# A change to a kernel

A Trainium2 kernel in raw Bass. Each change is traced through the code before it is run; then its result is given, and at the end why.

## The inputs

From the reference program:

~~~python
kernel_name = 'mk_seq_postln_d2_jaxref_r8_8be355'
~~~

The reference program's inputs, by name, type and shape:

~~~text
L0_attn_x: float32 [16, 256, 128]
L0_attn_Wqkv: float32 [128, 384]
L0_attn_Wo: float32 [128, 128]
L0_attn_bo: float32 [128]
L0_ffn_router_weight: float32 [128, 8]
L0_ffn_gate_up_proj: float32 [8, 128, 256]
L0_ffn_gate_up_proj_bias: float32 [8, 256]
L0_ffn_down_proj: float32 [8, 128, 128]
L0_ffn_down_proj_bias: float32 [8, 128]
L1_attn_Wq: float32 [256, 128]
L1_attn_Wk: float32 [256, 128]
L1_attn_Wv: float32 [128, 128]
L1_attn_Wo: float32 [128, 128]
L1_ffn_gate_w: float32 [8, 128]
L1_ffn_ln_gamma: float32 [128]
L1_ffn_ln_beta: float32 [128]
L1_ffn_fc1s: float32 [8, 512, 128]
L1_ffn_b1s: float32 [8, 512]
L1_ffn_fc2s: float32 [8, 128, 512]
L1_ffn_b2s: float32 [8, 128]
~~~

## The kernel

This version passes the check below. Parts that the changes do not touch are left out, as marked.

~~~python
from contextlib import ExitStack
import concourse.bass as bass
from concourse import mybir
F32 = mybir.dt.float32
BF16 = mybir.dt.bfloat16
ALU = mybir.AluOpType
ACT = mybir.ActivationFunctionType
I32 = mybir.dt.int32
U16 = mybir.dt.uint16
AX_X = mybir.AxisListType.X
P = 128
NB, T, C = 16, 256, 128
NTOK = NB * T
NTILE = NTOK // P
H, HD = 16, 8
HV = HD + 1
VW = 32
F1 = 4 * C
W1 = 2 * F1 + 4 + C
CH = 512
NCH = NTOK // CH
FD = 16
E = 8
ALPHA, LIMIT = 1.702, 7.0
CAP = NTOK // E
# ... lines 26 to 31 stand in the diff
NPART = 3
BUFS1, AHEAD1 = 4, 2
NLOAD1 = 6
PART_ORDER = ((0, 1, 2), (2, 1, 0))
# ... lines 36 to 39 left out
UH = 8
NU = NB * H // UH
EPS = 1e-5
RSQRT_SEED = 0x5F3759DF
BIG = 1e30
QROWS = 7
SROWS = 6 * HD + QROWS + 3
BUFS = 8
LEAD = 3
# ... lines 49 to 51 left out
def after(eng, sem, n):
    if isinstance(n, int) and n <= 0:
        return
    eng.wait_ge(sem, n)
class Semaphores:
    def __init__(self, nc):
# ... lines 58 to 63 stand in the diff
    def __exit__(self, *exc):
        if exc[0] is None:
            self.nc.clear_and_free_semaphores(self.taken)
            self.nc.all_engine_barrier()
# ... lines 68 to 71 left out
def layer0_attention(nc, io, xn, norm, consts):
    scratch = [nc.dram_tensor(f"scratch0_{n}", [NCH, NSTORE, P, CH], BF16, kind="Internal").ap() for n in "qk"]
    with ExitStack() as keep:
        v_all = keep.enter_context(nc.sbuf_tensor("v_all0", [P, NTILE, H, HV], F32))
        wo = keep.enter_context(nc.sbuf_tensor("wo0", [P, P], F32))
        bo = keep.enter_context(nc.sbuf_tensor("bo0", [P, 1, C], F32))
        stacks = [keep.enter_context(nc.sbuf_tensor(f"{n}st0", [P, BUFS, 4, T], BF16)) for n in "qk"]
        project_layer0(nc, io, scratch, stacks, v_all, wo, bo, xn, consts)
        attend_softmax(nc, io, stacks, scratch, v_all, xn, norm, consts, wo, bo)
# ... lines 81 to 92 left out
        def sb(name, shape, dt=F32):
            return ctx.enter_context(nc.sbuf_tensor(name, shape, dt))
        def ps(name, shape, dt=F32):
            return ctx.enter_context(nc.psum_tensor(name, shape, dt))
        phase = consts["semaphores"]
        def sem(name):
            return phase.take(name)
        ident, ident_bf = consts["ident"], consts["ident_bf"]
# ... lines 101 to 103 left out
        wqk = sb("wqk", [P, 4, P])
        wv = sb("wv", [P, P])
# ... lines 106 to 109 left out
        resid = sb("resid", [P, 2, CH])
        parts = sb("parts", [P, 4, 3, CH], BF16)
        ps_b = [ps(f"ps_b{i}", [P, 1024]) for i in range(2)]
        ps_a = [ps(f"ps_a{i}", [P, 512]) for i in range(2)]
        ps_qk = [[ps_b[j][:, 512 * i:512 * i + 512] for i in range(2)] for j in range(2)]
        ps_v = ps_a[0]
# ... lines 116 to 126 left out
        s_proj = sem("qk_projected")
        s_rot = sem("qk_psum_read")
        s_rope = sem("qk_roped")
        s_hi = sem("hi_done")
        s_r1 = sem("residual_done")
        s_mid = sem("mid_done")
        s_lo = sem("lo_done")
        s_store = [sem(f"parts_stored{i}") for i in range(4)]
        s_vp = sem("v_projected")
        s_vc = sem("v_copied")
# ... lines 137 to 239 left out
                def chunk(k, u):
                    c = 2 * k + u
                    for j in range(2):
                        n = 2 * c + j
                        act.wait_ge(s_rope, n + 1)
                        after(act, s_store[2 * u + j], 32 * k)
                        nc.scalar.activation(parts[:, 2 * u + j, MID_HI_LO[0], :], roped[:, j, :], ACT.Copy).then_inc(s_hi, 1)
                    for j in range(2):
                        act.wait_ge(s_r1, 2 * c + j + 1)
                        nc.scalar.activation(parts[:, 2 * u + j, MID_HI_LO[1], :], resid[:, j, :], ACT.Copy).then_inc(s_mid, 1)
                    act.wait_ge(s_vp, c + 1)
                    nc.scalar.activation(v_all[:, bass.ds(4 * c, 4), :, 0:HD],
                                         ps_v[:, :].rearrange("p (t h d) -> p t h d", t=4, h=H), ACT.Copy).then_inc(s_vc, 1)
# ... lines 253 to 259 left out
                def chunk(k, u):
                    for j in range(2):
                        n = 4 * k + 2 * u + j
                        pool.wait_ge(s_hi, n + 1)
                        after(pool, s_mid, n - 1)
                        after(pool, s_lo, n - 1)
                        nc.gpsimd.tensor_tensor(resid[:, j, :], roped[:, j, :], parts[:, 2 * u + j, MID_HI_LO[0], :], ALU.subtract)\
                            .then_inc(s_r1, 1)
                    for j in range(2):
                        pool.wait_ge(s_mid, 4 * k + 2 * u + j + 1)
                        nc.gpsimd.tensor_tensor(parts[:, 2 * u + j, MID_HI_LO[2], :], resid[:, j, :],
                                                parts[:, 2 * u + j, MID_HI_LO[1], :],
                                                ALU.subtract).then_inc(s_lo, 1)
# ... lines 273 to 281 left out
def expert_layer0(nc, xn, stats, norm, norm_out, consts):
    ident, ident_bf = consts["ident"], consts["ident_bf"]
    with ExitStack() as ctx:
        def sb(name, shape, dt=F32):
            return ctx.enter_context(nc.sbuf_tensor(f"m0_{name}", shape, dt))
        def ps(name, shape, dt=F32):
            return ctx.enter_context(nc.psum_tensor(f"m0_{name}", shape, dt))
        phase = consts["semaphores"]
        def sem(name):
            return phase.take(f"m0_{name}")
# ... lines 292 to 303 left out
        shift = sb("shift", [P, NTILE])
# ... lines 305 to 317 left out
        ps_d, ps_r = ps("ps_d", [P, CH]), ps("ps_r", [P, CH])
# ... lines 319 to 322 left out
        s_bd = sem("down_bias_split")
        s_x1 = sem("tile_normalised")
# ... lines 325 to 330 stand in the diff
        s_lc = sem("logit_rows_copied")
        s_lt = sem("logits_transposed")
# ... lines 333 to 354 left out
        with nc.Block() as block:
# ... lines 356 to 456 left out
            def _(ve):
                done = [0]
                def step(ins):
                    done[0] += 1
                    ins.then_inc(s_rt, 1)
                    ve.wait_ge(s_rt, done[0])
                def normalise(c):
                    for t in range(4 * c, 4 * c + 2):
                        nc.vector.tensor_scalar(xn[:, t, :], xn[:, t, :], stats[:, t, 0:1], norm.rstd[:, t:t + 1],
                                                ALU.subtract, ALU.mult).then_inc(s_x1, 1)
# ... lines 467 to 529 left out
                def add_residual(c):
                    ve.wait_ge(s_dn, E * c + E)
                    nc.vector.tensor_tensor(xn[:, 4 * c:4 * c + 4, :], ps_sum[c % 2][:, :].rearrange("p (t c) -> p t c", t=4),
                                            xn[:, 4 * c:4 * c + 4, :], ALU.add).then_inc(s_y, 1)
# ... lines 534 to 536 left out
                        nc.vector.bn_stats(bns[:, t, :], xn[:, t, :]).then_inc(s_bn, 1)
                def merge_rows(c):
# ... lines 539 to 550 stand in the diff
                normalise(4)
                pick_second(0)
                normalise(5)
# ... lines 554 to 564 left out
                for n in range(1, E * NCH):
# ... lines 566 to 578 left out
                    if e == 4 and c > 0:
# ... lines 580 to 594 stand in the diff
                    act_e.wait_ge(s_xp, c + 1)
                    nc.scalar.activation(x1T[:, c * CH:(c + 1) * CH], ps_w[c % 2][:, :], ACT.Copy).then_inc(s_xT, 1)
                def copy_scores(c):
                    act_e.wait_ge(s_lg, c + 1)
                    after(act_e, s_lt, c - 1)
                    nc.scalar.activation(lgT[:, c % 2, :], ps_d[:, 0:P], ACT.Copy).then_inc(s_lc, 1)
                def runner_up(group):
                    h = slice(4 * groups[group][0], 4 * groups[group][1])
                    act_e.wait_ge(s_ro, group + 1)
                    nc.scalar.activation(rs[4][:, h, :], rs[4][:, h, :], ACT.Exp).then_inc(s_ra, 1)
                def copy_weights(c):
                    act_e.wait_ge(s_wtp, c + 1)
# ... lines 607 to 609 left out
                    nc.scalar.activation(wTp[0:32, c % 2, :], ps_sum[c % 2][0:32, 0:CH // 2].bitcast(BF16), ACT.Copy).then_inc(s_wT, 1)
                def take_gate(n):
                    act_e.wait_ge(s_g, n + 1)
                    after(act_e, s_gc, n - 1)
                    nc.scalar.activation(gate[:, n % 2, :], ps_g[n % 2][:, :], ACT.Identity, bias=bgu[:, n % E, 0:1]).then_inc(s_gb, 1)
                def take_up(n):
                    act_e.wait_ge(s_u, n + 1)
                    after(act_e, s_ucl, n - 1)
                    nc.scalar.activation(up[:, n % 2, :], ps_u[n % 2][:, :], ACT.Identity, bias=bup[:, n % E:n % E + 1]).then_inc(s_uc, 1)
                def tanh(n):
# ... lines 620 to 626 stand in the diff
                normalise(4)
                copy_x(1)
                copy_scores(0)
                normalise(5)
                copy_x(2)
# ... lines 632 to 636 left out
                act_e.wait_ge(s_bup, 1)
# ... lines 638 to 661 left out
            def _(pool):
                def product(n):
                    after(pool, s_gl, n - 1)
                    pool.wait_ge(s_gc, n + 1)
                    pool.wait_ge(s_ucl, n + 1)
# ... lines 667 to 672 stand in the diff
                        nc.gpsimd.memset(wtp[:, :, :], 0.0).then_inc(s_wz, 1)
# ... lines 674 to 676 left out
                nc.gpsimd.tensor_tensor(bdr[:, 0, :], bd[:, :], bdp[:, 0, :], ALU.subtract).then_inc(s_bd, 1)
# ... lines 678 to 680 left out
                nc.gpsimd.tensor_tensor(bdr[:, 1, :], bdr[:, 0, :], bdp[:, 1, :], ALU.subtract).then_inc(s_bd, 1)
# ... lines 682 to 685 left out
def layer1_attention(nc, io, xn, stats, norm, norm_out, consts):
    scratch = [nc.dram_tensor(f"scratch1_{n}", [NCH, NPART, 2 * P, CH], BF16, kind="Internal").ap() for n in "qk"]
    with ExitStack() as keep:
        v_all = keep.enter_context(nc.sbuf_tensor("v_all1", [P, NTILE, H, HV], F32))
# ... lines 690 to 695 stand in the diff
    for name in names:
        st, sc = stacks["qk".index(name)], scratch["qk".index(name)]
        src = sc[u // 4, :, :, :].rearrange("s (d h) t -> (s d) h t", h=H)[:, h0:h0 + UH, t0:t0 + T]
        for s0, part, n in SLOT_RUNS[name]:
            sp.dma_start(st[FD * s0:FD * (s0 + n), u % BUFS1, :, :],
                         src[FD * part:FD * (part + n), :, :]).then_inc(done, 16)
def project_layer1(nc, stacks, scratch, v_all, xn, stats, norm, consts):
    ident = consts["ident"]
    with ExitStack() as ctx:
        def sb(name, shape, dt=F32):
            return ctx.enter_context(nc.sbuf_tensor(f"p1_{name}", shape, dt))
        def ps(name, shape, dt=F32):
            return ctx.enter_context(nc.psum_tensor(f"p1_{name}", shape, dt))
        phase = consts["semaphores"]
# ... lines 710 to 725 stand in the diff
        s_hi = sem("hi_done")
        s_r1 = sem("residual_done")
        s_mid = sem("mid_done")
        s_lo = sem("lo_done")
        s_store = [sem(f"parts_stored{i}") for i in range(8)]
# ... lines 731 to 736 stand in the diff
                for c in range(NCH):
                    for i in range(4):
                        n = 4 * (c % 2) + i
                        sp.wait_ge(s_lo, 4 * c + i + 1)
                        half = P * (i % 2)
                        dst = scratch[i // 2][c, :, half:half + P, :].rearrange("s p t -> p s t")
                        sp.dma_start(dst, parts[:, n, :, :]).then_inc(s_store[n], 16)
                    if c == 2:
                        for n in range(4):
                            sp.wait_ge(s_store[n], 16)
                    if 2 <= c < 2 + 2 * AHEAD1:
                        load_slot(sp, (c - 2) // 2, stacks, scratch, s_first, "qk"[c % 2])
                for n in range(8):
                    sp.wait_ge(s_store[n], 16 * (NCH // 2))
# ... lines 751 to 874 stand in the diff
        def sb(name, shape, dt=F32):
            return ctx.enter_context(nc.sbuf_tensor(f"c_{name}", shape, dt))
        def ps(name, shape):
            return ctx.enter_context(nc.psum_tensor(f"c_{name}", shape, F32))
        phase = consts["semaphores"]
        def sem(name):
            return phase.take(f"c_{name}")
# ... lines 882 to 891 left out
        level, base = sb("level", [P, 4]), sb("base", [P, 4])
        flag = sb("flag", [P, 3])
        reached, thr, need, before_sel = [sb(n, [P, 1]) for n in ("reached", "thr", "need", "before_sel")]
        before = sb("before", [P, 2])
        ones = sb("ones", [P, T])
        more, equal, order, sel, rank, place = [sb(n, [P, T]) for n in ("more", "equal", "order", "sel", "rank", "place")]
        passed = sb("passed", [P, 2, CAP], BF16)
        whole, part = sb("whole", [P, T], I32), sb("part", [P, T], I32)
        low, high = sb("low", [P, T], BF16), sb("high", [P, T], BF16)
        hot_a = sb("hot_a", [P, NT, SLOTA, E], BF16)
        hot_b = sb("hot_b", [P, SLOTB, T], BF16)
        owned = sb("owned", [P, SLOTB, E])
# ... lines 904 to 913 left out
        vx, vt, rstd, shift = [sb(n, [P, NT]) for n in ("vx", "vt", "rstd", "shift")]
        ps_x = [ps(f"ps_x{i}", [P, CH]) for i in range(2)]
        ps_s = ps("ps_s", [P, CH])
        ps_c = ps("ps_c", [P, CH])
        ps_t = ps("ps_t", [P, CH])
        ps_l = ps("ps_l", [P, CH])
        ps_i = ps("ps_i", [P, CH])
        ps_y, ps_h, ps_o = ps_x[0], (ps_x[1], ps_s), (ps_t, ps_l)
# ... lines 922 to 927 stand in the diff
        s_th = sem("tanh_done")
# ... lines 929 to 946 left out
        s_hot = sem("onehots_ready")
# ... lines 948 to 963 left out
        s_ag = sem("row_stats_merged")
        s_inv = [sem(f"spread_inverted{i}") for i in range(2)]
        s_sh = sem("shift_ready")
# ... lines 967 to 978 left out
        with nc.Block() as block:
# ... lines 980 to 1004 left out
            def _(pe):
                def turn(c):
                    pe.wait_ge(s_x3, 3 * c + 3)
                    pe.wait_ge(s_x3p, c + 1)
                    after(pe, s_xT, c - 1)
                    for t in range(4):
                        last = nc.tensor.transpose(ps_x[c % 2][:, t * P:(t + 1) * P], xn[:, 4 * c + t, :], ident[:, :])
                    last.then_inc(s_xp, 1)
# ... lines 1013 to 1037 left out
                for half in range(2):
                    last = nc.tensor.transpose(ps_t[:, T + half * P:T + half * P + P], place[:, half * P:half * P + P], ident[:, :])
                last.then_inc(s_ptp, 1)
                pe.wait_ge(s_pass, 2)
                for k in range(4):
# ... lines 1043 to 1054 stand in the diff
                    last = nc.tensor.matmul(ps_i[SLOTB * a:SLOTB * a + SLOTB, 0:4 * E], rows[:, :], sel4[:, a, :].bitcast(BF16),
                                            start=False, stop=True, skip_group_check=True)
                last.then_inc(s_ix, 1)
                def transpose(e):
                    pe.wait_ge(s_y[e % YBUFS], 64 * (e // YBUFS) + 64)
                    after(pe, s_yT, e)
                    for a in range(4):
                        last = nc.tensor.transpose(ps_y[:, a * P:(a + 1) * P], y[:, e % YBUFS, a, 0:C], ident[:, :])
                    last.then_inc(s_yp, 1)
# ... lines 1064 to 1091 left out
            def _(ve):
                v, done = nc.vector, [0]
                def step(ins):
                    done[0] += 1
                    ins.then_inc(s_st, 1)
                    ve.wait_ge(s_st, done[0])
# ... lines 1098 to 1103 stand in the diff
                step(v.tensor_tensor(var3[:, :], norm.rstd[:, :], norm.rstd[:, :], ALU.mult))
                v.tensor_tensor(var3[:, :], var3[:, :], stats[:, :, 1], ALU.mult).then_inc(s_v3, 1)
                ve.wait_ge(s_v3, 1)
                invert_root(nc, ve, s_yr, var3[:, :], yx[:, :], yt[:, :], yr[:, :])
                step(v.memset(ones[:, :], 1.0))
                ve.wait_ge(s_th, 1)
                v.tensor_scalar(score[:, :], tanh[:, :], 1.0, 0.5, ALU.add, ALU.mult).then_inc(s_score, 1)
# ... lines 1111 to 1143 left out
                v.scalar_tensor_tensor(place[:, :], rank[:, :], -(NTOK + 1.0), sel[:, :], ALU.add, ALU.mult).then_inc(s_place, 1)
                for half in range(2):
                    v.tensor_scalar(passed[:, half, :], slot[:, :], rank[:, half * P + P - 1:half * P + P], None, ALU.is_ge).then_inc(s_pass, 1)
                ve.wait_ge(s_ptp, 1)
                step(v.tensor_scalar(whole[:, :], ps_t[:, T:2 * T], float(NTOK), None, ALU.add))
                step(v.tensor_scalar(part[:, :], whole[:, :], SLOTB - 1, None, ALU.bitwise_and))
                v.tensor_tensor(high[:, :], whole[:, :], part[:, :], ALU.subtract).then_inc(s_st, 1)
                done[0] += 1
                step(v.tensor_copy(low[:, :], part[:, :]))
                for i in range(SLOTA):
# ... lines 1154 to 1163 stand in the diff
                v.tensor_copy(idx[:, :, :], ps_i[:, 0:4 * E].rearrange("p (k e) -> p k e", k=4)).then_inc(s_end, 1)
                def scale(e):
# ... lines 1166 to 1168 left out
                    nc.vector.tensor_copy(kept[:, u, :, :], y[:, e % YBUFS, :, C + e:C + e + 1]).then_inc(s_kp, 1)
                    after(ve, s_h, 4 * (e - 1))
                    nc.vector.tensor_scalar(yT[:, u, :], ps_y[:, :], gb[:, 0:1], gb[:, 1:2], ALU.mult, ALU.add).then_inc(s_yT, 1)
# ... lines 1172 to 1195 left out
                def invert(group):
                    h = slice(quarter * groups[group][0], quarter * groups[group][1])
                    ve.wait_ge(s_ag, h.stop)
                    invert_root(nc, ve, s_inv[group], ostats[:, h, 1], vx[:, h], vt[:, h], rstd[:, h])
                    nc.vector.scalar_tensor_tensor(shift[:, h], ostats[:, h, 0], -1.0, rstd[:, h], ALU.mult, ALU.mult).then_inc(s_sh, 1)
# ... lines 1201 to 1210 left out
            def _(act):
# ... lines 1212 to 1235 left out
                for i in range(4):
                    act.wait_ge(s_sh, 1 if i < groups[0][1] else 2)
                    for t in tiles(1, i):
                        nc.scalar.activation(xn[:, t, :], xn[:, t, :], ACT.Identity, scale=rstd[:, t:t + 1],
                                             bias=shift[:, t:t + 1]).then_inc(s_na, 1)
            @block.gpsimd
# ... lines 1242 to 1247 stand in the diff
                pool.wait_ge(s_x3, 3 * NCH)
                pool.wait_ge(s_x3p, NCH)
                for t in range(1, NT, 2):
                    nc.gpsimd.tensor_scalar(yn[:, t, 0:C], xn[:, t, :], yr[:, t:t + 1], None, ALU.mult).then_inc(s_ynp, 1)
                def gather(e, parts=range(4)):
# ... lines 1253 to 1282 left out
                for i in range(4):
                    pool.wait_ge(s_sh, 1 if i < groups[0][1] else 2)
                    pool.wait_ge(s_in[i], 16)
                    for t in tiles(2, i):
# ... lines 1287 to 1304 stand in the diff
    ident, ident_bf, tri4 = consts["ident"], consts["ident_bf"], consts["tri4"]
    qst, kst = stacks
    with ExitStack() as ctx:
        def sb(name, shape, dt=F32):
            return ctx.enter_context(nc.sbuf_tensor(f"a0_{name}", shape, dt))
        def ps(name, shape, dt=F32):
            return ctx.enter_context(nc.psum_tensor(f"a0_{name}", shape, dt))
        phase = consts["semaphores"]
        def sem(name):
            return phase.take(f"a0_{name}")
# ... lines 1315 to 1326 left out
        ps_x = ps("ps_x", [P, 512])
# ... lines 1328 to 1362 left out
        with nc.Block() as block:
# ... lines 1364 to 1531 left out
            def _(ve):
# ... lines 1533 to 1543 left out
                def normalise(n):
                    src = ps_y[:, 0:2 * P].rearrange("p (q h d) -> p q h d", q=2, h=UH)
                    h0 = UH * (n % 2)
                    ve.wait_ge(s_tp, n + 1)
                    after(ve, s_on, n)
                    nc.vector.reciprocal(rden[:, :, :, :], src[:, :, :, HD:HV]).then_inc(s_rd, 1)
                    ve.wait_ge(s_rd, n + 1)
                    if n % 2 == 0:
                        after(ve, s_aT, n // 2)
                    nc.vector.tensor_tensor(att[:, :, h0:h0 + UH, :], src[:, :, :, 0:HD],
                                            rden[:, :, :, :].to_broadcast([P, 2, UH, HD]), ALU.mult).then_inc(s_on, 1)
# ... lines 1555 to 1567 left out
                for u in range(-LEAD, NU + 2):
# ... lines 1569 to 1575 left out
                        merge_rows(b - 1)
                    if 0 <= u - 1 < NU:
# ... lines 1578 to 1585 stand in the diff
                    r = 3 * u + j
                    act.wait_ge(s_b, r + 1)
# ... lines 1588 to 1590 left out
                def copy_max(w):
                    act.wait_ge(s_mT, w + 1)
                    nc.scalar.activation(mT[:, w % 2, :], ps_y[0:48, 0:64].bitcast(BF16), ACT.Copy).then_inc(s_mTc, 1)
                def copy_out(n):
                    act.wait_ge(s_pv, n + 1)
                    after(act, s_tp, n - 1)
                    nc.scalar.activation(outT[:, n % 2, :], ps_x[:, 0:T], ACT.Copy).then_inc(s_ev, 1)
# ... lines 1598 to 1666 left out
def attend_taylor(nc, stacks, scratch, v_all, xn, norm, consts, wo):
    depth = 6 * FD
    scale = FD ** -0.5
    ident, upper = consts["ident"], consts["upper"]
    qst, kst = stacks
    with ExitStack() as ctx:
        def sb(name, shape, dt=F32):
            return ctx.enter_context(nc.sbuf_tensor(f"a1_{name}", shape, dt))
        def ps(name, shape, dt=F32):
            return ctx.enter_context(nc.psum_tensor(f"a1_{name}", shape, dt))
        phase = consts["semaphores"]
        def sem(name):
            return phase.take(f"a1_{name}")
# ... lines 1680 to 1691 left out
        ps_x = [ps(f"ps_x{i}", [P, 512]) for i in range(2)]
# ... lines 1693 to 1711 left out
        s_aTc = sem("attention_rows_copied")
        s_o = sem("output_projected")
        s_y = sem("residual_added")
        s_bn = sem("row_stats_taken")
        with nc.Block() as block:
            @block.sync
            def _(sp):
                for u in range(AHEAD1, NU):
# ... lines 1720 to 1722 left out
            def _(pe):
# ... lines 1724 to 1806 left out
            def _(ve):
# ... lines 1808 to 1820 left out
                def normalise(u):
                    src = ps_y[:, 0:2 * P].rearrange("p (q h d) -> p q h d", q=2, h=UH)
                    h0 = UH * (u % 2)
                    ve.wait_ge(s_tp, u + 1)
                    nc.vector.tensor_tensor(den[:, :, :, :], src[:, :, :, HD:HV], seen_n[:, :, :, :].to_broadcast([P, 2, UH, 1]), ALU.add).then_inc(s_de, 1)
                    ve.wait_ge(s_pre, u // 2 + 1)
                    nc.vector.tensor_tensor(num[:, :, :, :], src[:, :, :, 0:HD], pre[:, (u // 2) % 2, :, h0:h0 + UH, :], ALU.add).then_inc(s_num, 1)
                    ve.wait_ge(s_de, u + 1)
                    after(ve, s_on, u)
                    nc.vector.reciprocal(rden[:, :, :, :], den[:, :, :, :]).then_inc(s_rd, 1)
                    ve.wait_ge(s_rd, u + 1)
                    ve.wait_ge(s_num, u + 1)
                    if u % 2 == 0:
                        after(ve, s_aT, u // 2)
                    nc.vector.tensor_tensor(att[:, :, h0:h0 + UH, :], num[:, :, :, :],
                                            rden[:, :, :, :].to_broadcast([P, 2, UH, HD]), ALU.mult).then_inc(s_on, 1)
# ... lines 1837 to 1854 left out
                for u in range(1, NU + 2):
# ... lines 1856 to 1860 left out
                    if u - 1 < NU:
                        copy_out(u - 1)
                    if u - 1 < NU:
                        normalise(u - 1)
                    if b is not None:
                        add_residual(b)
# ... lines 1867 to 1874 stand in the diff
                    act.wait_ge(s_b, r + 1)
# ... lines 1876 to 1878 left out
            def _(pool):
# ... lines 1880 to 1889 left out
                def take_v(b):
# ... lines 1891 to 1893 left out
                    for m in range(2):
                        ins = nc.gpsimd.tensor_copy(dst[:, :, 48 * m:48 * m + HV], src[:, :, m, :])
# ... lines 1896 to 1904 left out
def program(nc, io):
    with ExitStack() as ctx:
        def sb(name, shape, dt=F32):
            return ctx.enter_context(nc.sbuf_tensor(name, shape, dt))
        xn = sb("xn", [P, NTILE, C])
        stats = sb("stats", [P, NTILE, 2])
        consts = {"ident": sb("ident", [P, P]), "ident_bf": sb("ident_bf", [P, P], BF16),
                  "tri4": sb("tri4", [P, 4, P], BF16), "upper": sb("upper", [P, P]), "ones_sq": sb("ones_sq", [P, P])}
        consts["later"] = {
            "wr": sb("wr", [P, 32]), "sel": sb("sel", [P, E, P], U16), "desc": sb("desc", [P, E]), "bgu": sb("bgu", [P, E, 2]),
            "wgu": sb("wgu", [P, E, 2, P]), "wd0": sb("wd", [P, E, C]), "bd0": sb("bd", [P, C]),
            "wqk1": sb("wqk1", [P, 4, P]), "wv1": sb("wv1", [P, P]), "wo1": sb("wo1", [P, P]), "gb1": sb("gb1", [P, 2]),
            "wgp": sb("wgp", [P, 4, 32]), "table": sb("table", [P, 4 * ROUNDS]), "same": sb("same", [P, P], U16),
# ... lines 1918 to 1929 stand in the diff
    import numpy as np
# ... lines 1931 to 1935 left out
    half = HD // 2
# ... lines 1937 to 1946 left out
    wqk = np.stack([wqkv[:, dh], wqkv[:, dh_swap], wqkv[:, P + dh], wqkv[:, P + dh_swap]], axis=1)
# ... lines 1948 to 1955 left out
    own = block_of[None, :] == np.arange(QROWS)[:, None]
# ... lines 1957 to 1964 left out
    for part in range(3):
# ... lines 1966 to 2005 left out
    arrays, io = {}, {}
# ... lines 2007 to 2009 left out
        io[name] = nc.dram_tensor(f"in_{name}", v.shape, _mybir.dt.from_np(v.dtype), kind="ExternalInput").ap()
# ... lines 2011 to 2014 left out
~~~

## The check

Each version is built for the chip and then run in the instruction-level simulator with its race detector on. The run must end, and the outputs must be finite and agree with the reference within bounds. A version can fail by a data race, a semaphore race, a deadlock, NaN or inf, wrong values, a read of memory that it has not written, or a refusal by the build. The simulator fills memory that was never written with NaN and refuses most reads of bytes that still belong to an earlier tile. The race detector takes semaphore waits and drains, with what follows from them, as order. Queue order serves between TensorE's matmuls and transposes, except in the row-tile case below; on another engine it does not order a compute instruction's write after an earlier compute instruction's read, whatever the distance. It also counts as data races, when nothing orders them, two engines on one PSUM bank and 32-partition quadrant, reads included; two matmuls from different row tiles of one tiling mode into one bank and quadrant; and two Pool instructions in which different Q7 cores both read or both write the same 16 partitions, the cores being counted from each operand's start partition. A wait on an engine's compute instruction covers its earlier compute instructions. Most reads of SBUF or PSUM bytes last written under another tensor's name are refused, padding included.

## Change 1, to the kernel above

~~~diff
--- before.py
+++ after.py
@@ -26,6 +26,7 @@
 ROUNDS = 13
 SLOTA, SLOTB = 16, 32
 YBUFS = 3
+HOT_PARTS = ((0, 10), (10, SLOTB))
 OUT_SPLIT = ((0, 5, 3), (0, 5, 3), (4, 2, 2), (4, 3, 1))
 ROW = C + E
 DEN_EPS = 1e-12
@@ -58,6 +59,8 @@
         self.nc, self.taken = nc, []
     def __enter__(self):
         return self
+    def release(self):
+        self.nc.clear_and_free_semaphores(self.taken)
     def take(self, name):
         self.taken.append(self.nc.alloc_semaphore(name))
         return self.taken[-1]
@@ -325,6 +328,7 @@
         s_x1a = sem("tile_normalised_by_act")
         s_x1p = sem("tile_normalised_by_pool")
         s_sh = sem("shift_ready")
+        s_inv = sem("spread_inverted")
         s_xp = sem("x_transposed")
         s_xT = sem("x_rows_copied")
         s_lg = sem("logit_rows_ready")
@@ -539,12 +543,16 @@
                     ve.wait_ge(s_bn, 4 * c + 4)
                     for t in range(4 * c, 4 * c + 4):
                         norm_out.merge(bns, t)
+                def make_shift(h):
+                    nc.vector.scalar_tensor_tensor(shift[:, h], stats[:, h, 0], -1.0, norm.rstd[:, h], ALU.mult, ALU.mult).then_inc(s_sh, 1)
                 normalise(0)
-                nc.vector.scalar_tensor_tensor(shift[:, :], stats[:, :, 0], -1.0, norm.rstd[:, :], ALU.mult, ALU.mult).then_inc(s_sh, 1)
+                make_shift(slice(0, norm.early))
                 normalise(1)
                 nc.vector.tensor_scalar(bup[:, :], bgu[:, :, 1], 1.0, None, ALU.add).then_inc(s_bup, 1)
                 normalise(2)
                 normalise(3)
+                norm.invert_rest(ve, s_inv)
+                make_shift(slice(norm.early, NTILE))
                 keep_logits(0)
                 keep_logits(1)
                 pick_first(0)
@@ -580,15 +588,19 @@
                         row_stats(c - 1)
                     if e == 6 and c > 0:
                         merge_rows(c - 1)
+                    if n == E * (NCH - 1):
+                        norm_out.seed_early(ve)
+                    if E * (NCH - 1) < n <= E * (NCH - 1) + 3:
+                        norm_out.refine_early(ve, n - E * (NCH - 1) - 1)
                 weigh(E * NCH - 1)
                 add_residual(NCH - 1)
                 row_stats(NCH - 1)
                 merge_rows(NCH - 1)
-                norm_out.invert(ve)
             @block.scalar
             def _(act_e):
                 def normalise(c):
                     t = 4 * c + 2
+                    act_e.wait_ge(s_sh, 1 if t < norm.early else 2)
                     nc.scalar.activation(xn[:, t, :], xn[:, t, :], ACT.Identity, scale=norm.rstd[:, t:t + 1],
                                          bias=shift[:, t:t + 1]).then_inc(s_x1a, 1)
                 def copy_x(c):
@@ -620,7 +632,6 @@
                     act_e.wait_ge(s_gc, n + 1)
                     after(act_e, s_gl, n - 1)
                     nc.scalar.activation(th[:, n % 2, :], gatec[:, n % 2, :], ACT.Tanh, scale=ALPHA / 2).then_inc(s_th, 1)
-                act_e.wait_ge(s_sh, 1)
                 for c in range(4):
                     normalise(c)
                 copy_x(0)
@@ -667,6 +678,7 @@
                     nc.gpsimd.tensor_tensor(prod[:, n % 2, :], upc[:, n % 2, :], gatec[:, n % 2, :], ALU.mult).then_inc(s_pr, 1)
                 for c in range(NCH):
                     t = 4 * c + 3
+                    after(pool, s_inv, 12 if t >= norm.early else 0)
                     nc.gpsimd.tensor_scalar(xn[:, t, :], xn[:, t, :], stats[:, t, 0:1], norm.rstd[:, t:t + 1],
                                             ALU.subtract, ALU.mult).then_inc(s_x1p, 1)
                     if c == 3:
@@ -690,6 +702,7 @@
         stacks = [keep.enter_context(nc.sbuf_tensor(f"{n}st1", [P, BUFS1, UH, T], BF16)) for n in "qk"]
         wo = consts["later"]["wo1"]
         project_layer1(nc, stacks, scratch, v_all, xn, stats, norm, consts)
+        consts["layer0"].release()
         attend_taylor(nc, stacks, scratch, v_all, xn, norm_out, consts, wo)
 def load_slot(sp, u, stacks, scratch, done, names="qk"):
     h0, t0 = UH * (u % 2), T * ((u // 2) % 2)
@@ -710,16 +723,16 @@
         def sem(name):
             return phase.take(f"p1_{name}")
         wqk, wv = consts["later"]["wqk1"], consts["later"]["wv1"]
-        x2 = sb("x2", [P, 2, 4, C])
         x2T = sb("x2T", [P, 2, CH])
-        resid = sb("resid", [P, 2, CH])
+        resid = sb("resid", [P, 4, CH])
         parts = sb("parts", [P, 8, 3, CH], BF16)
         ps_qk = [ps(f"ps_qk{i}", [P, CH]) for i in range(4)]
         ps_x = [ps(f"ps_x{i}", [P, CH]) for i in range(2)]
         ps_v = ps("ps_v", [P, CH])
         s_ones = sem("ones_set")
+        s_inv = sem("spread_inverted")
         s_x2 = sem("tile_normalised")
-        s_back = sem("x2_kept")
+        s_x2p = sem("tile_normalised_by_pool")
         s_xp = sem("x_transposed")
         s_xT = sem("x_rows_copied")
         s_proj = sem("qk_projected")
@@ -731,6 +744,8 @@
         s_first = sem("first_stacks_loaded")
         s_vp = sem("v_projected")
         s_vc = sem("v_copied")
+        def part(c, i, level):
+            return parts[:, 4 * (c % 2) + i, PART_ORDER[i // 2][level], :]
         with nc.Block() as block:
             @block.sync
             def _(sp):
@@ -751,124 +766,120 @@
                 sp.wait_ge(s_first, 16 * AHEAD1 * NLOAD1)
             @block.tensor
             def _(pe):
-                def turn(c, u):
-                    pe.wait_ge(s_x2, 4 * c + 4)
+                def turn(c):
+                    pe.wait_ge(s_x2, 3 * c + 3)
+                    pe.wait_ge(s_x2p, c + 1)
                     after(pe, s_xT, c - 1)
                     for t in range(4):
-                        last = nc.tensor.transpose(ps_x[u][:, t * P:(t + 1) * P], x2[:, u, t, :], ident[:, :])
+                        last = nc.tensor.transpose(ps_x[c % 2][:, t * P:(t + 1) * P], xn[:, 4 * c + t, :], ident[:, :])
                     last.then_inc(s_xp, 1)
-                def chunk(c, u, more=True):
-                    if more:
-                        turn(c + 1, 1 - u)
+                turn(0)
+                for c in range(NCH):
+                    if c + 1 < NCH:
+                        turn(c + 1)
                     pe.wait_ge(s_xT, c + 1)
                     for i in range(4):
                         after(pe, s_r1, 4 * c + i - 3)
-                        nc.tensor.matmul(ps_qk[i][:, :], wqk[:, i, :], x2T[:, u, :], start=True, stop=True).then_inc(s_proj, 1)
+                        nc.tensor.matmul(ps_qk[i][:, :], wqk[:, i, :], x2T[:, c % 2, :], start=True, stop=True).then_inc(s_proj, 1)
                     after(pe, s_vc, c)
                     for t in range(4):
-                        last = nc.tensor.matmul(ps_v[:, t * P:(t + 1) * P], x2T[:, u, t * P:(t + 1) * P], wv[:, :],
+                        last = nc.tensor.matmul(ps_v[:, t * P:(t + 1) * P], x2T[:, c % 2, t * P:(t + 1) * P], wv[:, :],
                                                 start=True, stop=True)
                     last.then_inc(s_vp, 1)
-                turn(0, 0)
-                for u in range(2):
-                    chunk(u, u)
-                with pe.Fori(1, NCH // 2 - 1) as k:
-                    for u in range(2):
-                        chunk(2 * k + u, u)
-                chunk(NCH - 2, 0)
-                chunk(NCH - 1, 1, more=False)
             @block.vector
             def _(ve):
-                nc.vector.memset(v_all[:, :, :, HD:HV], 1.0).then_inc(s_ones, 1)
-                def normalise(c, u):
-                    after(ve, s_xp, c - 1)
-                    after(ve, s_back, c - 1)
-                    for t in range(4):
-                        nc.vector.tensor_scalar(x2[:, u, t, :], xn[:, bass.ds(4 * c + t, 1), :],
-                                                stats[:, bass.ds(4 * c + t, 1), 0:1], norm.rstd[:, bass.ds(4 * c + t, 1)],
+                def normalise(c):
+                    for t in range(4 * c, 4 * c + 3):
+                        nc.vector.tensor_scalar(xn[:, t, :], xn[:, t, :], stats[:, t, 0:1], norm.rstd[:, t:t + 1],
                                                 ALU.subtract, ALU.mult).then_inc(s_x2, 1)
-                    ve.wait_ge(s_x2, 4 * c + 4)
-                    nc.vector.tensor_scalar(xn[:, bass.ds(4 * c, 4), :], x2[:, u, :, :], 1.0, None, ALU.mult).then_inc(s_back, 1)
-                def residuals(c, u):
-                    for i in range(4):
-                        n = 4 * c + i
-                        ve.wait_ge(s_hi, n + 1)
-                        after(ve, s_lo, n - 1)
-                        nc.vector.tensor_tensor(resid[:, i % 2, :], ps_qk[i][:, :], parts[:, 4 * u + i, PART_ORDER[i // 2][0], :],
-                                                ALU.subtract).then_inc(s_r1, 1)
-                for u in range(2):
-                    normalise(u, u)
-                for u in range(2):
-                    normalise(2 + u, u)
-                    residuals(u, u)
-                with ve.Fori(2, NCH // 2) as k:
-                    for u in range(2):
-                        normalise(2 * k + u, u)
-                        residuals(2 * k + u - 2, u)
-                for u in range(2):
-                    residuals(NCH - 2 + u, u)
+                def residual(c, i):
+                    n = 4 * c + i
+                    ve.wait_ge(s_hi, n + 1)
+                    after(ve, s_lo, n - 3)
+                    nc.vector.tensor_tensor(resid[:, i, :], ps_qk[i][:, :], part(c, i, 0), ALU.subtract).then_inc(s_r1, 1)
+                normalise(0)
+                normalise(1)
+                norm.invert_rest(ve, s_inv)
+                for c in range(NCH):
+                    residual(c, 0)
+                    residual(c, 1)
+                    if c + 2 < NCH:
+                        normalise(c + 2)
+                    residual(c, 2)
+                    residual(c, 3)
+                    ve.wait_ge(s_vp, c + 1)
+                    ve.wait_ge(s_ones, 1)
+                    nc.vector.tensor_copy(v_all[:, 4 * c:4 * c + 4, :, 0:HD],
+                                          ps_v[:, :].rearrange("p (t h d) -> p t h d", t=4, h=H)).then_inc(s_vc, 1)
             @block.scalar
             def _(act):
-                act.wait_ge(s_ones, 1)
-                def copy_x(c, u):
+                def copy_x(c):
                     act.wait_ge(s_xp, c + 1)
                     after(act, s_vp, c - 1)
-                    nc.scalar.activation(x2T[:, u, :], ps_x[u][:, :], ACT.Copy).then_inc(s_xT, 1)
-                def chunk(c, k, u, more=True):
-                    for i in range(5):
-                        n = 4 * c + i
-                        if i < 4:
-                            act.wait_ge(s_proj, n + 1)
-                            after(act, s_store[4 * u + i], 16 * k)
-                            nc.scalar.activation(parts[:, 4 * u + i, PART_ORDER[i // 2][0], :], ps_qk[i][:, :], ACT.Copy).then_inc(s_hi, 1)
-                        if i == 1 and more:
-                            copy_x(c + 1, 1 - u)
-                        if i > 0:
-                            act.wait_ge(s_r1, n)
-                            nc.scalar.activation(parts[:, 4 * u + i - 1, PART_ORDER[(i - 1) // 2][1], :],
-                                                 resid[:, (i - 1) % 2, :], ACT.Copy).then_inc(s_mid, 1)
-                    act.wait_ge(s_vp, c + 1)
-                    nc.scalar.activation(v_all[:, bass.ds(4 * c, 4), :, 0:HD],
-                                         ps_v[:, :].rearrange("p (t h d) -> p t h d", t=4, h=H), ACT.Copy).then_inc(s_vc, 1)
-                copy_x(0, 0)
-                for u in range(2):
-                    chunk(u, 0, u)
-                with act.Fori(1, NCH // 2 - 1) as k:
-                    for u in range(2):
-                        chunk(2 * k + u, k, u)
-                for u in range(2):
-                    chunk(NCH - 2 + u, NCH // 2 - 1, u, more=u == 0)
+                    nc.scalar.activation(x2T[:, c % 2, :], ps_x[c % 2][:, :], ACT.Copy).then_inc(s_xT, 1)
+                def hi(c, i):
+                    act.wait_ge(s_proj, 4 * c + i + 1)
+                    after(act, s_store[4 * (c % 2) + i], 16 * (c // 2))
+                    nc.scalar.activation(part(c, i, 0), ps_qk[i][:, :], ACT.Copy).then_inc(s_hi, 1)
+                def mid(c, i):
+                    act.wait_ge(s_r1, 4 * c + i + 1)
+                    nc.scalar.activation(part(c, i, 1), resid[:, i, :], ACT.Copy).then_inc(s_mid, 1)
+                copy_x(0)
+                for c in range(NCH):
+                    hi(c, 0)
+                    hi(c, 1)
+                    mid(c, 0)
+                    if c + 1 < NCH:
+                        copy_x(c + 1)
+                    hi(c, 2)
+                    mid(c, 1)
+                    hi(c, 3)
+                    mid(c, 2)
+                    mid(c, 3)
             @block.gpsimd
             def _(pool):
-                def chunk(c, u):
-                    for i in range(4):
-                        pool.wait_ge(s_mid, 4 * c + i + 1)
-                        nc.gpsimd.tensor_tensor(parts[:, 4 * u + i, PART_ORDER[i // 2][2], :], resid[:, i % 2, :],
-                                                parts[:, 4 * u + i, PART_ORDER[i // 2][1], :],
-                                                ALU.subtract).then_inc(s_lo, 1)
-                for u in range(2):
-                    chunk(u, u)
-                with pool.Fori(1, NCH // 2) as k:
-                    for u in range(2):
-                        chunk(2 * k + u, u)
+                def normalise(c):
+                    t = 4 * c + 3
+                    after(pool, s_inv, 12 if t >= norm.early else 0)
+                    nc.gpsimd.tensor_scalar(xn[:, t, :], xn[:, t, :], stats[:, t, 0:1], norm.rstd[:, t:t + 1],
+                                            ALU.subtract, ALU.mult).then_inc(s_x2p, 1)
+                def lo(c, i):
+                    pool.wait_ge(s_mid, 4 * c + i + 1)
+                    nc.gpsimd.tensor_tensor(part(c, i, 2), resid[:, i, :], part(c, i, 1), ALU.subtract).then_inc(s_lo, 1)
+                normalise(0)
+                normalise(1)
+                nc.gpsimd.memset(v_all[:, :, :, HD:HV], 1.0).then_inc(s_ones, 1)
+                for c in range(NCH):
+                    lo(c, 0)
+                    lo(c, 1)
+                    if c + 2 < NCH:
+                        normalise(c + 2)
+                    lo(c, 2)
+                    lo(c, 3)
+def invert_seed(nc, ve, sem, var, x, t, out):
+    nc.vector.tensor_scalar(x, var, EPS, None, ALU.add).then_inc(sem, 1)
+    ve.wait_ge(sem, 1)
+    nc.vector.tensor_scalar(t.bitcast(I32), x.bitcast(I32), 1, None, ALU.logical_shift_right).then_inc(sem, 1)
+    ve.wait_ge(sem, 2)
+    nc.vector.tensor_scalar(out.bitcast(I32), t.bitcast(I32), -1.0, float(RSQRT_SEED), ALU.mult, ALU.add).then_inc(sem, 1)
+    ve.wait_ge(sem, 3)
+def invert_refine(nc, ve, sem, x, t, out, turn):
+    n = 3 * turn + 3
+    nc.vector.tensor_tensor(t, out, out, ALU.mult).then_inc(sem, 1)
+    ve.wait_ge(sem, n + 1)
+    nc.vector.scalar_tensor_tensor(t, t, -0.5, x, ALU.mult, ALU.mult).then_inc(sem, 1)
+    ve.wait_ge(sem, n + 2)
+    nc.vector.scalar_tensor_tensor(out, t, 1.5, out, ALU.add, ALU.mult).then_inc(sem, 1)
+    ve.wait_ge(sem, n + 3)
 def invert_root(nc, ve, sem, var, x, t, out):
-    steps = [0]
-    def step(ins):
-        steps[0] += 1
-        ins.then_inc(sem, 1)
-        ve.wait_ge(sem, steps[0])
-    step(nc.vector.tensor_scalar(x, var, EPS, None, ALU.add))
-    step(nc.vector.tensor_scalar(t.bitcast(I32), x.bitcast(I32), 1, None, ALU.logical_shift_right))
-    step(nc.vector.tensor_scalar(out.bitcast(I32), t.bitcast(I32), -1.0, float(RSQRT_SEED), ALU.mult, ALU.add))
-    for _ in range(3):
-        step(nc.vector.tensor_tensor(t, out, out, ALU.mult))
-        step(nc.vector.scalar_tensor_tensor(t, t, -0.5, x, ALU.mult, ALU.mult))
-        step(nc.vector.scalar_tensor_tensor(out, t, 1.5, out, ALU.add, ALU.mult))
+    invert_seed(nc, ve, sem, var, x, t, out)
+    for turn in range(3):
+        invert_refine(nc, ve, sem, x, t, out, turn)
 def finish_layer1(nc, io, xn, stats, norm, consts):
     ident, F = consts["ident"], F1
     wgp, table, same, lower, slot, row, own, sel4, tilew, gb = [consts["later"][n] for n in (
         "wgp", "table", "same", "lower", "slot", "row", "own", "sel4", "tilew", "gb1")]
-    NT, HALF = NTILE, SLOTB // 2
+    NT = NTILE
     sum_d = nc.dram_tensor("sum", [NTOK, C], F32, kind="Internal").ap()
     rows_d = nc.dram_tensor("normed", [NTOK, ROW], F32, kind="Internal").ap()
     with ExitStack() as ctx:
@@ -922,6 +933,7 @@
         found = (ps_l, ps_c)
         s_x3 = sem("tile_normalised")
         s_x3p = sem("tile_normalised_by_pool")
+        s_rest = sem("spread_inverted")
         s_xp = sem("x_transposed")
         s_xT = sem("x_rows_copied")
         s_sc = sem("scores_ready")
@@ -1043,12 +1055,12 @@
                     for half in range(2):
                         nc.tensor.matmul(ps_i[:, E * k:E * k + E], passed[:, half, k * P:k * P + P], tilew[:, :].bitcast(BF16),
                                          start=k == 0 and half == 0, stop=False, skip_group_check=True)
-                for half in range(2):
-                    pe.wait_ge(s_hot, SLOTA + HALF * (half + 1))
+                for half, (b0, b1) in enumerate(HOT_PARTS):
+                    pe.wait_ge(s_hot, SLOTA + b1)
                     for t in range(NT):
                         here = slice(E * t, E * t + E)
-                        last = nc.tensor.matmul(found[half][:, 0:HALF * E], hot_a[:, t, :, :].rearrange("p a e -> p (a e)"),
-                                                hot_b[:, HALF * half:HALF * (half + 1), here], start=t == 0, stop=t == NT - 1)
+                        last = nc.tensor.matmul(found[half][:, 0:E * (b1 - b0)], hot_a[:, t, :, :].rearrange("p a e -> p (a e)"),
+                                                hot_b[:, b0:b1, here], start=t == 0, stop=t == NT - 1)
                     last.then_inc(s_l, 1)
                 pe.wait_ge(s_rows, 2)
                 for a in range(4):
@@ -1098,6 +1110,8 @@
                 v.tensor_copy(level[:, :], table[:, 0:4]).then_inc(s_st, 1)
                 done[0] += 1
                 for c in range(NCH):
+                    if c == 4:
+                        norm.invert_rest(ve, s_rest)
                     for t in range(4 * c, 4 * c + 3):
                         v.tensor_scalar(xn[:, t, :], xn[:, t, :], stats[:, t, 0:1], norm.rstd[:, t:t + 1],
                                         ALU.subtract, ALU.mult).then_inc(s_x3, 1)
@@ -1154,10 +1168,10 @@
                     v.tensor_scalar(hot_a[:, :, i, :], high[:, :].rearrange("p (t e) -> p t e", e=E), float(SLOTB * i), row[:, 0:1], ALU.is_equal, ALU.mult).then_inc(s_hot, 1)
                 for i in range(SLOTB):
                     v.tensor_scalar(hot_b[:, i, :], low[:, :], float(i), None, ALU.is_equal).then_inc(s_hot, 1)
-                for half in range(2):
-                    here = slice(HALF * half, HALF * (half + 1))
+                for half, (b0, b1) in enumerate(HOT_PARTS):
+                    here = slice(b0, b1)
                     ve.wait_ge(s_l, half + 1)
-                    step(v.tensor_tensor(owned[:, here, :], found[half][:, 0:HALF * E].rearrange("p (b e) -> p b e", e=E), own[:, here, :], ALU.mult))
+                    step(v.tensor_tensor(owned[:, here, :], found[half][:, 0:E * (b1 - b0)].rearrange("p (b e) -> p b e", e=E), own[:, here, :], ALU.mult))
                     with nc.allow_low_precision("rows are whole numbers up to 127"):
                         v.reduce_sum(rows[:, here], owned[:, here, :], AX_X).then_inc(s_rows, 1)
                 ve.wait_ge(s_ix, 1)
@@ -1242,6 +1256,7 @@
             def _(pool):
                 for c in range(NCH):
                     t = 4 * c + 3
+                    after(pool, s_rest, 12 if t >= norm.early else 0)
                     nc.gpsimd.tensor_scalar(xn[:, t, :], xn[:, t, :], stats[:, t, 0:1], norm.rstd[:, t:t + 1],
                                             ALU.subtract, ALU.mult).then_inc(s_x3p, 1)
                 pool.wait_ge(s_yr, 12)
@@ -1287,18 +1302,25 @@
                         nc.gpsimd.tensor_scalar(xn[:, t, :], xn[:, t, :], ostats[:, t, 0:1], rstd[:, t:t + 1],
                                                 ALU.subtract, ALU.mult).then_inc(s_np, 1)
 class Norm:
-    def __init__(self, nc, ctx, name, stats, phase, n=NTILE):
-        self.nc, self.stats, self.n = nc, stats, n
-        self.ve = ctx.enter_context(nc.sbuf_tensor(f"{name}_ve", [P, n], F32))
-        self.t = ctx.enter_context(nc.sbuf_tensor(f"{name}_t", [P, n], F32))
-        self.rstd = ctx.enter_context(nc.sbuf_tensor(f"{name}_rstd", [P, n], F32))
+    def __init__(self, nc, ctx, name, stats, phase, early):
+        self.nc, self.stats, self.early = nc, stats, early
+        self.ve = ctx.enter_context(nc.sbuf_tensor(f"{name}_ve", [P, NTILE], F32))
+        self.t = ctx.enter_context(nc.sbuf_tensor(f"{name}_t", [P, NTILE], F32))
+        self.rstd = ctx.enter_context(nc.sbuf_tensor(f"{name}_rstd", [P, NTILE], F32))
         self.s_ag = phase.take(f"{name}_row_stats_merged")
         self.s_r = phase.take(f"{name}_rstd")
     def merge(self, bns, t):
         self.nc.vector.bn_aggr(self.stats[:, t, :], bns[:, t, :]).then_inc(self.s_ag, 1)
-    def invert(self, ve):
-        ve.wait_ge(self.s_ag, self.n)
-        invert_root(self.nc, ve, self.s_r, self.stats[:, :, 1], self.ve[:, :], self.t[:, :], self.rstd[:, :])
+    def seed_early(self, ve):
+        h = slice(0, self.early)
+        ve.wait_ge(self.s_ag, self.early)
+        invert_seed(self.nc, ve, self.s_r, self.stats[:, h, 1], self.ve[:, h], self.t[:, h], self.rstd[:, h])
+    def refine_early(self, ve, turn):
+        h = slice(0, self.early)
+        invert_refine(self.nc, ve, self.s_r, self.ve[:, h], self.t[:, h], self.rstd[:, h], turn)
+    def invert_rest(self, ve, sem):
+        h = slice(self.early, NTILE)
+        invert_root(self.nc, ve, sem, self.stats[:, h, 1], self.ve[:, h], self.t[:, h], self.rstd[:, h])
 def attend_softmax(nc, io, stacks, scratch, v_all, xn, norm, consts, wo, bo):
     fill_rows, score_rows, max_row = 6 * HD + QROWS, SROWS, 6 * HD + QROWS
     scale = HD ** -0.5
@@ -1578,8 +1600,11 @@
                         normalise(u - 1)
                     if b is not None:
                         row_stats(b)
+                    if u == NU:
+                        norm.seed_early(ve)
+                        for turn in range(3):
+                            norm.refine_early(ve, turn)
                 merge_rows(NB - 1)
-                norm.invert(ve)
             @block.scalar
             def _(act):
                 def exp(u, j):
@@ -1867,8 +1892,11 @@
                         if b > 0:
                             merge_rows(b - 1)
                         row_stats(b)
+                    if u == NU:
+                        norm.seed_early(ve)
+                        for turn in range(3):
+                            norm.refine_early(ve, turn)
                 merge_rows(NB - 1)
-                norm.invert(ve)
             @block.scalar
             def _(act):
                 for r in range(3 * NU):
@@ -1918,12 +1946,12 @@
             "lower": sb("lower", [P, P], U16), "slot": sb("slot", [P, CAP]), "row": sb("row", [P, 1]), "own": sb("own", [P, SLOTB, E]),
             "sel4": sb("sel4", [P, 4, 4 * E], U16), "tilew": sb("tilew", [P, E], U16),
         }
+        consts["layer0"] = consts["semaphores"] = Semaphores(nc)
+        norm_a, norm_b = [Norm(nc, ctx, f"norm_{n}", stats, consts["layer0"], early) for n, early in (("a", 28), ("b", 24))]
+        layer0_attention(nc, io, xn, norm_a, consts)
+        expert_layer0(nc, xn, stats, norm_a, norm_b, consts)
         with Semaphores(nc) as consts["semaphores"]:
-            norm_a, norm_b = [Norm(nc, ctx, f"norm_{n}", stats, consts["semaphores"]) for n in "ab"]
-            layer0_attention(nc, io, xn, norm_a, consts)
-            expert_layer0(nc, xn, stats, norm_a, norm_b, consts)
-        with Semaphores(nc) as consts["semaphores"]:
-            norm_c = Norm(nc, ctx, "norm_c", stats, consts["semaphores"])
+            norm_c = Norm(nc, ctx, "norm_c", stats, consts["semaphores"], 28)
             layer1_attention(nc, io, xn, stats, norm_b, norm_c, consts)
             finish_layer1(nc, io, xn, stats, norm_c, consts)
 def kernel(**inputs):
~~~

### Trace

1. The hunks in order.
 - `HOT_PARTS` splits 32 columns as 10 and 22.
 - `Semaphores.release` clears and frees with nothing after it.
 - Expert: new `s_inv`, `make_shift` in two slices, `invert_rest`, and `norm_out.seed_early`/`refine_early` at n = 56 to 59. The act wait moves into the tiles, and Pool's tiles gain a new wait on `s_inv`.
 - `layer1_attention` calls `consts["layer0"].release()` between its two parts.
 - `project_layer1` is unrolled: x2 is dropped, resid has 4 slots, xn is normalised in place, Pool takes every fourth tile, and v_all is copied by Vector.
 - `invert_root` is split into seed and refine.
 - `finish_layer1`: `s_rest`, `HOT_PARTS`, and a Pool wait.
 - `Norm` gains `early` (28, 24, 28). Both attentions seed at `u == NU`. `program` holds the layer 0 semaphores outside a `with`.

2. Inversion counts. `invert_seed` waits 1, 2, 3. `invert_refine` starts from `n = 3 * turn + 3`, so its waits run 4 to 12. Every step waits on its own increment before the next one reads. The total is 12, matching `pool.wait_ge(s_yr, 12)`.

3. Can `seed_early` wait for ever? In the expert, `E * (NCH - 1)` = 56 is c = 7, e = 0. `merge_rows(c - 1)` at e = 6 has run for c = 1 to 6, giving 6 × 4 = 24 increments, equal to early = 24. In the attentions NU = 32 and each batch gives two merges. The unit order allows b = 15 no earlier than u = 32, the last trip is u = 33, and two units make a batch. At u = 32 batches 0 to 13 at least have been merged, or 28. The exact `b` line is left out, but both placements reach 28.

4. `invert_rest` does not wait on `s_ag`: who orders stats[28:32]? The last `merge_rows` is in the preceding Block. The original projection's last ACT copy into v_all increments only `s_vc`, whose eighth value nobody awaits, yet the next function reads v_all from another engine. The end of a Block therefore supplies completion there, and it covers these statistics too.

5. Expert consumers. Vector issues `make_shift(0:28)`, and after twelve waited steps `make_shift(28:32)`. ACT waits 1 for t = 2 to 26 and 2 for t = 30. Pool waits `s_inv` 12 for t = 31 only, and t = 27 uses an early column. Vector reaches t = 28 after `invert_rest`. Nothing Vector does before `invert_rest` waits on Pool or ACT, so no cycle forms. The early and rest columns of `ve`, `t` and `rstd` are disjoint.

6. Projection, slots.
 - resid[i]: writing n waits `s_lo` n−3, so lo of n−4 is done. That lo waited for mid, so both readers have finished.
 - ps_qk[i]: PE waits `s_r1` 4c+i−3, and residual waited `s_hi`, so the ACT and Vector reads are past.
 - parts: hi at c = 2 waits 16 on its store, and mid and lo follow hi.
 - x2T: copy_x(c+1) waits `s_vp` c, so chunk c−1 has been read.
 - ps_x: turn(c+1) waits `s_xT` c.
 - ps_v: PE waits `s_vc` c, and Vector waits `s_vp` c+1.

7. Projection, progress. At c = 0: turn(0), turn(1), then copy_x(0) feeds the q and k matmuls. hi 0 and 1, mid 0 and copy_x(1) follow, with the Vector residuals beside them. At c = 4 Pool normalises t = 27 and needs `s_inv` 12, which Vector issued before its loop. At c = 7 no turn remains, and Vector waits `s_vp` 8, which PE reaches after `s_vc` 7. No cycle. Pool's memset of the ones columns precedes `s_ones`, which Vector awaits, and those columns are apart from 0:HD. Pool touches no PSUM, as the Trainium skill's GPSIMD page requires.

8. Space: x2 frees 2·4·128·4 = 4096 bytes and resid adds 2·512·4 = 4096 bytes, so growth is nil.

9. Finish. The parts take 80 and 176 fp32 columns, inside a 512-column bank. The waits are 16+10 = 26 and 16+32 = 48, the order in which hot_b is built. The owned and own slices have widths 10 and 22, matching. Whether ps_c columns 128 to 175 hold something live lies in omitted lines. `s_rest` 12 guards t = 31, and Vector inverts at c = 4, ahead of t = 28.

10. Does anything order the clear in `release` before a reuse? The old path ran `clear_and_free_semaphores(self.taken)` and then `all_engine_barrier()`. `release` runs only the first line. It comes after project_layer1's Block, so every old wait is behind it: `s_r`, `s_ag` and the m0_ names are finished, and attend_taylor uses norm_c. The earlier side is ordered.

11. The later side. The numbers return to the allocator, and `attend_taylor` at once calls `phase.take(f"a1_{name}")` many times. Its Block then has `sync`, `tensor`, `vector`, scalar and Pool streams waiting and incrementing. The Trainium skill's overview says each engine has its own instruction stream and they meet only through semaphores, so a clear issued on one engine holds back no other. If an a1_ semaphore takes a freed number, PE or ACT may wait while the old expert value still stands, or an early increment may be wiped. The printed lines put no barrier between that clear and the new Block; only `__exit__` has one. Which free number is handed out first is not printed, so reuse is likely rather than shown.

12. Weighing. The arithmetic, slots and deadlock paths all close. The one open edge is the clear in `release` against attend_taylor's first waits and increments, which would show as a semaphore race. If the allocator gives fresh numbers, or Block entry synchronises, the version should pass, and its riskiest access would then be `invert_rest` reading the late stats, closed by the Block end. The forecast leans to the semaphore race.

Verdict before the run: it fails with a semaphore race (chance of passing: 45 in 100).

### Result

The version failed with a semaphore race.

~~~text
SemaphoreRace: SP (I-9250) increments semaphore 102:a1_stack_loaded2 from 0 to 16 but is not ordered after Pool (I-9246), which cleared it: on hardware the increment may land before that and be discarded.
~~~

## Why change 1 failed

Another version passed the same check. Against the failing version:

~~~diff
--- before.py
+++ after.py
@@ -702,7 +702,6 @@
         stacks = [keep.enter_context(nc.sbuf_tensor(f"{n}st1", [P, BUFS1, UH, T], BF16)) for n in "qk"]
         wo = consts["later"]["wo1"]
         project_layer1(nc, stacks, scratch, v_all, xn, stats, norm, consts)
-        consts["layer0"].release()
         attend_taylor(nc, stacks, scratch, v_all, xn, norm_out, consts, wo)
 def load_slot(sp, u, stacks, scratch, done, names="qk"):
     h0, t0 = UH * (u % 2), T * ((u // 2) % 2)
@@ -1738,6 +1737,7 @@
         s_o = sem("output_projected")
         s_y = sem("residual_added")
         s_bn = sem("row_stats_taken")
+        consts["layer0"].release()
         with nc.Block() as block:
             @block.sync
             def _(sp):
~~~

The cause is `consts["layer0"].release()` standing between `project_layer1(...)` and `attend_taylor(...)`. `release` runs only `self.nc.clear_and_free_semaphores(self.taken)`. The other user of that call, `__exit__`, follows it with `self.nc.all_engine_barrier()`; in the passing kernel that barrier protected the reuse.

The freed numbers go back to the allocator, and `attend_taylor` then takes its names through `phase.take(f"a1_{name}")`. The message shows number 102 now called `a1_stack_loaded2`. Pool (I-9246) clears it, and SP (I-9250) increments it from 0 to 16 in the new Block. Nothing makes SP's stream follow Pool's clear. The deciding rule comes from the message: an increment of a reused semaphore number must be ordered after the clear that freed it.

The repair moves `release()` below the a1_ `sem(...)` calls, just before `with nc.Block() as block:`. The numbers are then still taken when the a1_ names are allocated, so the a1_ names printed before it get other numbers and the clear touches none of them. That removes this pair rather than hiding it. Later users of the freed numbers, such as the c_ names, come after attend_taylor's Block; the repaired version passed.

A chip would be harmed: the message says the increment may be discarded, and the overview page says engines run in parallel and meet only through semaphores. A waiter on the loaded stack would then likely hang; not run.

The trace in hindsight. The forecast was right, and steps 10 and 11 decided it: the clear lacks a barrier on its later side, and "an early increment may be wiped" is the reported event. The result settles two doubts of steps 11 and 12: the allocator does reuse a freed number, and Block entry does not order SP after Pool's clear.

Step 11's other branch, an engine waiting while "the old expert value still stands", is not what the message reports.

Step 4 holds: its "another engine" speaks of the v_all example, whose last copy was on ACT, while the late statistics are written by `bn_aggr` and read by `invert_rest`, both on Vector but in different Blocks. Step 3 rested on the left-out `b` line, and step 9 left the `ps_c` columns open; the repaired version's pass covers both in the simulator.

To carry over. When a change frees semaphores outside the scope that used to end in a barrier, check which names are allocated next and whether anything orders every engine's first increment of a reused number after the clear.
